# A change to a kernel

A Trainium2 kernel in raw Bass. Each change is traced through the code before it is run; then its result is given, and at the end why.

## The inputs

From the reference program:

~~~python
kernel_name = 'mk_perceiver_d2_seqx_r4_2c8ace'
~~~

The reference program's inputs, by name, type and shape:

~~~text
x: float32 [1, 128, 256]
ctx_768: float32 [1, 12544, 192]
mask_1x1xSxS2_bk0: bool [1, 1, 128, 12544]
L0_xattn_Wq: float32 [256, 256]
L0_xattn_bq: float32 [256]
L0_xattn_Wk: float32 [192, 256]
L0_xattn_bk: float32 [256]
L0_xattn_Wv: float32 [192, 256]
L0_xattn_bv: float32 [256]
L0_xattn_Wo: float32 [256, 256]
L0_xattn_bo: float32 [256]
L0_attn_Wk: float32 [64, 256]
L0_attn_Wv: float32 [64, 256]
L0_attn_Wq: float32 [64, 256]
L0_attn_Wg: float32 [1, 256]
L0_attn_bg: float32 [1]
L0_attn_Wo: float32 [256, 64]
L0_ffn_W1: float32 [1024, 256]
L0_ffn_b1: float32 [1024]
L0_ffn_W2: float32 [256, 1024]
L0_ffn_b2: float32 [256]
L1_xattn_ln_gamma: float32 [256]
L1_xattn_ln_beta: float32 [256]
L1_xattn_Wq: float32 [256, 1024]
L1_xattn_Wkv: float32 [192, 2048]
L1_xattn_Wo: float32 [1024, 256]
L1_xattn_bo: float32 [256]
L1_attn_Wq: float32 [256, 256]
L1_attn_Wk: float32 [256, 256]
L1_attn_Wv: float32 [256, 256]
L1_attn_Wo: float32 [256, 256]
L1_attn_alibi_slopes: float32 [16]
L1_attn_power: float32 [1]
L1_ffn_packed_weight: int32 [16384]
L1_ffn_weight_scale: float32 [1]
L1_ffn_bias: float32 [256]
~~~

## The kernel

This version passes the check below. Parts that the changes do not touch are left out, as marked.

~~~python
from contextlib import ExitStack
import numpy as np
import concourse.bass as bass
from concourse import mybir
F32 = mybir.dt.float32
F32R = mybir.dt.float32r
BF16 = mybir.dt.bfloat16
I32 = mybir.dt.int32
U8 = mybir.dt.uint8
ALU = mybir.AluOpType
ACT = mybir.ActivationFunctionType
AX_X = mybir.AxisListType.X
AX_XY = mybir.AxisListType.XY
P = 128
T = 128
C = 256
CKV = 192
S2 = 12544
H = 16
# ... lines 20 to 25 left out
CH = 896
NCH = S2 // CH
TPC = CH // P
NB = CH // 2
HALVES = 2 * TPC
GROUPS = H // 2
NSUP = NCH // 2
WARM_UP = 4
TURN_WARM = 12
UNIT = 2 * P
NUNIT = S2 // UNIT
OUTER = 7
INNER_UNITS = NUNIT // OUTER
GROUP = 4
GK = GROUP * UNIT
# ... lines 41 to 45 left out
K_ID, K_TRI, K_ONE, K_DIST, K_SEL, K_HEAD = 0, 128, 256, 384, 512, 640
K_PAR = 648
K_COUNT = 650
K_HOT = 714
K_END = 745
R_BV0, R_BO0, R_B2, R_BO1, R_FB = range(5)
# ... lines 52 to 91 stand in the diff
TURNS = ["x0", "o0", "x1", "x2", "x3", "x4", "o4", "x5"]
def turn(tag):
    return TURNS.index(tag) + 1
class Signals(dict):
# ... lines 96 to 101 left out
def perceiver(nc, a, out):
    with ExitStack() as ctx:
        S = Signals(nc, ctx)
        def sb(name, shape, dt=F32):
            return ctx.enter_context(nc.sbuf_tensor(name, shape, dt))
        ps = ctx.enter_context(nc.psum_tensor("ps", [P, 8, 512], F32))
        raw = sb("raw", [P, 2, CH])
        ct = sb("ct", [P, 2, 3, CH], F32R)
        khl = sb("khl", [P, 2, 2, CH], F32R)
        ks = sb("ks", [P, 2 * GROUPS * CH], F32R)
        qp = sb("qp", [P, 2, 2, T], F32R)
        dm = sb("dm", [P, 2, 4, T], F32R)
# ... lines 114 to 118 left out
        pr = sb("pr", [P, 4, 1024])
# ... lines 120 to 123 left out
        wv0 = sb("wv0", [P, 4, C], F32R)
# ... lines 125 to 148 left out
        nsel = sb("nsel", [P, P], F32R)
# ... lines 150 to 155 left out
        cu2 = sb("cu2", [P, H, 2])
# ... lines 157 to 162 left out
        large = sb("large", [P, 1])
        clipf = sb("clipf", [1, 1], I32)
        cnt = sb("cnt", [P, 64])
# ... lines 166 to 169 left out
        wsum = sb("wsum", [P, 2])
# ... lines 171 to 174 left out
        on = sb("on", [P, C])
# ... lines 176 to 197 left out
        fb = wraw_flat[:, 0:512].rearrange("p (h j) -> p h j", h=H)
# ... lines 199 to 208 left out
        ones = con[:, K_ONE:K_ONE + P]
        dist = con[:, K_DIST:K_DIST + P]
        headsel = con[:, K_HEAD:K_HEAD + 8]
        def bank(b, n=1):
            return ps[:, b:b + n, :].rearrange("p b n -> p (b n)")
# ... lines 214 to 217 left out
        def _(sp):
            def load(dst, src, name):
                sp.dma_start(dst, src).then_inc(S[name], 16)
# ... lines 221 to 229 left out
            def load_sum0(c):
                sp.wait_ge(S["e0_lo"], c + 1)
# ... lines 232 to 236 left out
            sp.wait_ge(S["qp"], 1)
            qs_v = qs[:, :].rearrange("p (t g n) -> p t g n", t=2, g=4)
            for slot, part in ((0, qp[:, :, :, :]), (1, qp_lo), (2, qp[:, :, :, :])):
                for g in range(4):
                    sp.dma_start(qs_v[32 * slot:32 * slot + 32, :, g, :].bitcast(F32),
                                 part[32 * g:32 * g + 32].rearrange("p t e q -> p t (e q)").bitcast(F32)
                                 ).then_inc(S["qs_rows"], 16)
            def stack_keys(c, b):
                sp.wait_ge(S["e0_khi"], 4 * c + 4)
                carry_wait()
                sp.wait_ge(S["e0_score"], HALVES * (c + 1))
                for slot, part in ((0, 0), (1, 0), (2, 1)):
                    if slot == 2:
                        carry_wait()
                        sp.wait_ge(S["e0_klo"], 4 * c + 4)
                    for g in range(4):
                        sp.dma_start(ks_v[32 * slot:32 * slot + 32, b, g::4, :].bitcast(F32),
                                     khl[32 * g:32 * g + 32, part, :, :].bitcast(F32)
                                     ).then_inc(S[f"e0_keys{b}"], 16)
            def spread_max(c):
                sp.wait_ge(S["e0_top"], 4 * c + 4)
                carry_wait()
                sp.wait_ge(S["e0_nm"], 16 * c)
                sp.dma_start(rows_d, qs[96:97, :].bitcast(F32)).then_inc(S["e0_row_out"], 16)
                sp.wait_ge(S["e0_row_out"], 16 * c + 16)
                carry_wait()
                sp.wait_ge(S["e0_ok"], HALVES * c)
# ... lines 264 to 285 left out
            for c in range(NCH - 4, NCH - 1):
                stack_keys(c + 1, (c + 1) % 2)
                if c == NCH - 4:
                    sp.wait_ge(S["mask_any"], 1)
# ... lines 290 to 294 left out
            sp.wait_ge(S["e0_nm"], 16 * NCH)
# ... lines 296 to 305 left out
            with sp.Fori(0, NGROUP // 2) as n:
                for b in range(2):
                    with sp.If(ngroups - 2 * n - b > 0):
                        g = 2 * n + b
                        sp.wait_ge(S["m1_split"], g + 1)
                        at = [sp.value_load(sup[0:1, 0, bass.ds(GROUP * g + i, 1)], min_val=0, max_val=NUNIT - 1)
                              for i in range(GROUP)]
                        for i in range(GROUP):
                            part = slice(UNIT * i, UNIT * i + UNIT)
# ... lines 315 to 318 left out
                        for i in range(GROUP):
                            word = b * GK // 4 + i * UNIT // 4
# ... lines 321 to 342 left out
        def _(pool):
            pool.sem_inc(S["e0_lo"], 1)
            pool.sem_inc(S["m1_negm"], 2)
            pool.sem_inc(S["e1_split"], 2)
            def carry_waits(at=2):
# ... lines 348 to 359 left out
            def split_lo0(c, b):
                pool.wait_ge(S["e0_hi"], c + 1)
                pool.wait_ge(S["e0_lo"], c + 1)
                nc.gpsimd.tensor_tensor(ct[:, b, X_AL, :], raw[:, 0, :], ct[:, b, X_AH, :].bitcast(F32),
                                        ALU.subtract).then_inc(S["e0_alo"], 1)
                pool.wait_ge(S["e0_alo"], c + 1)
                nc.gpsimd.tensor_tensor(ct[64:P, b, X_B, :], raw[64:P, 1, :],
                                        ct[64:P, b, X_B, :].bitcast(F32), ALU.subtract
                                        ).then_inc(S["e0_lo"], 1)
            def spread_half(c, b):
# ... lines 370 to 372 left out
                nc.gpsimd.tensor_tensor(dm[:, :, :, :].rearrange("p k j q -> p (k j) q"),
                                        ident.unsqueeze(1).to_broadcast([P, 8, T]),
                                        mr[:, b, 0:8].bitcast(F32).unsqueeze(2).to_broadcast([P, 8, T]), ALU.mult
                                        ).then_inc(S["e0_dm_half"], 1)
            split_lo0(0, 0)
# ... lines 378 to 388 stand in the diff
            while width > 1:
                nc.gpsimd.tensor_tensor(words[:, :, 0:width], words[:, :, 0:width], words[:, :, width:2 * width],
                                        ALU.add).then_inc(S["mask_halved"], 1)
                width, n = width // 2, n + 1
                pool.wait_ge(S["mask_halved"], n)
            nc.gpsimd.memset(ks[96:P, GROUPS * CH:].bitcast(F32), 1.0).then_inc(S["ks_ones"], 1)
# ... lines 395 to 402 stand in the diff
            pool.wait_ge(S["ld_ffw"], 32)
            pool.wait_ge(S["e0_lo"], NCH + 1)
            for n in range(4):
                w, k = ffw[:, 1024 * n:1024 * n + 1024], n // 2
# ... lines 407 to 419 left out
            pool.wait_ge(S["e0_vproj"], TPC * NCH)
# ... lines 421 to 441 left out
            nc.gpsimd.memset(pr[:, 2:4, :], 0.0).then_inc(S["first_zero"], 1)
# ... lines 443 to 445 left out
            with pool.Fori(0, OUTER) as n1:
                with pool.If(total - INNER_UNITS * n1 > 0):
                    with pool.Fori(0, INNER_UNITS) as n0:
                        with pool.If(total - INNER_UNITS * n1 - n0 > 0):
                            n = pool.snap(INNER_UNITS * n1 + n0)
                            for t in range(2):
# ... lines 452 to 467 left out
                                nc.gpsimd.tensor_tensor(cu[64:P, t, X_B, :], ru[64:P, t, 1, :],
                                                        cu[64:P, t, X_B, :].bitcast(F32), ALU.subtract
# ... lines 470 to 474 left out
        def _(act):
            act.sem_inc(S["e0_exp"], 2)
            act.sem_inc(S["m1_split"], 1)
            act.sem_inc(S["e1_v"], 1)
            def transposed(tag, src, dst):
                act.wait_ge(S["turned"], turn(tag))
                nc.scalar.copy(dst, src).then_inc(S["turned_sb"], 1)
            def xnT_copy(tag):
                transposed(tag, ps[:, 0, 0:2 * T], xnT[:, :, :].rearrange("p k t -> p (k t)"))
            act.wait_ge(S["ld_wkv0"], 48)
            for w, i in ((wk0, 0), (wv0, 1)):
                nc.scalar.copy(w[:, W_AH, :], wraw[:, i, 0, :])
# ... lines 487 to 498 stand in the diff
                act.wait_ge(S["e0_kproj"], 4 * c + i + 1)
                nc.scalar.activation(khl[:, 0, t, n * NB:(n + 1) * NB], ps[:, bank_of("K", i), 0:NB], ACT.Identity,
                                     bias=bk0[:, t:t + 1]).then_inc(S["e0_khi"], 1)
            def value_tile(c, b, t):
                act.wait_ge(S["e0_vproj"], TPC * c + t + 1)
                nc.scalar.copy(v17_v[:, b, t, :, 0:D0],
                               ps[:, bank_of("V", t), 0:C].rearrange("p (h d) -> p h d", h=H)).then_inc(S["e0_v"], 1)
            def max_row(c, i):
                act.wait_ge(S["e0_row"], 4 * c + i + 1)
                nc.scalar.copy(qs[96:P, 512 * i:512 * i + 512], ps[96:P, bank_of("R", i), :]).then_inc(S["e0_top"], 1)
            def fall_spread(c):
                act.wait_ge(S["e0_fall"], c + 1)
                act.wait_ge(S["e0_factor"], c)
                nc.scalar.activation(fb, fall[:, :].unsqueeze(2).to_broadcast([P, H, 32]), ACT.Exp
                                     ).then_inc(S["e0_spread"], 1)
            def factor_copy(c):
# ... lines 515 to 580 stand in the diff
                transposed(tag, ps[:, 0, 0:2 * T], onT[:, :, :].rearrange("p k t -> p (k t)"))
            onT_copy("o0")
            xnT_copy("x1")
# ... lines 584 to 586 left out
            nc.scalar.activation(g1[:, 0:1], ps[:, 1, M0:M0 + 1], ACT.Exp, bias=nbg[:, 0:1], scale=-1.0
                                 ).then_inc(S["ga_exp"], 1)
            nc.scalar.copy(on[:, 0:M0], ps[:, 1, 0:M0])
            nc.scalar.copy(onT[0:M0, :, :].rearrange("p k t -> p (k t)"), ps[0:M0, 2, 0:2 * T]
# ... lines 591 to 594 left out
            nc.scalar.activation(xn[:, 0:T], xn[:, 0:T], ACT.Exp).then_inc(S["ga_decay"], 1)
            act.wait_ge(S["ga_reads"], 1)
            nc.scalar.copy(onT[0:M0, 0, :], ps[0:M0, 6, 0:T]).then_inc(S["ga_reads_sb"], 1)
# ... lines 598 to 600 left out
            nc.scalar.copy(wv1[:, W_BH, :], wv1raw[:, 1, :]).then_inc(S["wv1_hi"], 1)
# ... lines 602 to 614 left out
            def group_split(g, b):
# ... lines 616 to 618 left out
                nc.scalar.copy(cg[0:64, b, 1, :], rb[0:64, :]).then_inc(S["m1_split"], 1)
# ... lines 620 to 622 left out
            for i in range(2):
                nc.scalar.copy(asp[:, 0, 1024 * i:1024 * i + 1024], bank(2 * i, 2)).then_inc(S["qa_hi"], 1)
            act.wait_ge(S["qb_ps"], 1)
            nc.scalar.copy(asp[:, 2, :], bank(4, 4)).then_inc(S["qb_hi"], 1)
# ... lines 627 to 630 left out
            for z in range(2):
                act.wait_ge(S["m1_row"], z + 1)
                nc.scalar.copy(asp[64:96, 3, 1024 * z:1024 * z + 1024], bank(2 * z, 2)[64:96, :]).then_inc(S["e1_exp"], 1)
            with act.Fori(0, OUTER) as n1:
                with act.If(total - INNER_UNITS * n1 > 0):
                    with act.Fori(0, INNER_UNITS) as n0:
                        with act.If(total - INNER_UNITS * n1 - n0 > 0):
                            n = act.snap(INNER_UNITS * n1 + n0)
                            for u in range(4):
# ... lines 640 to 644 left out
                                if u % 2 == 0:
# ... lines 646 to 648 left out
                                    nc.scalar.copy(v1[:, t, :], bank(6, 2)).then_inc(S["e1_v"], 1)
                    act.sem_inc(S["carried_act"], 1)
            for k in range(2):
                act.wait_ge(S["o1_ps"], k + 1)
                nc.scalar.copy(pr[:, 0, 512 * k:512 * k + 512], ps[:, 2 + k, :]).then_inc(S["o1_sb"], 1)
# ... lines 654 to 656 left out
            nc.scalar.copy(v17[:, 0:H * 17].rearrange("p (h d) -> p h d", h=H)[:, :, 0:D0],
                           ps[:, 2, 0:C].rearrange("p (h d) -> p h d", h=H)).then_inc(S["sa_kv"], 1)
            for k in range(2):
# ... lines 660 to 663 left out
                nc.scalar.activation(pr[:, k, :], pr[:, k, :], ACT.Ln, bias=expo[:, 1:2]).then_inc(S["sa_ln"], 1)
# ... lines 665 to 671 left out
        def _(dve):
            V = nc.vector
            steps = [0]
            def link(ins):
                steps[0] += 1
                ins.then_inc(S["dve_step"], 1)
                dve.wait_ge(S["dve_step"], steps[0])
# ... lines 679 to 687 left out
            def layernorm(tag, twice=False):
# ... lines 689 to 698 left out
                dve.wait_ge(S["dve_step"], steps[0])
# ... lines 700 to 718 left out
            V.tensor_copy(nsel[:, :], con[:, K_SEL:K_SEL + P]).then_inc(S["nsel"], 1)
# ... lines 720 to 727 left out
            link(V.tensor_copy(qp[:, :, :, :], qp_raw))
            link(V.tensor_tensor(qp_lo, qp_raw, qp[:, :, :, :].bitcast(F32), ALU.subtract))
            dve.sem_inc(S["qp"], 1)
            dve.wait_ge(S["mx0"], 1)
            link(V.tensor_scalar(mr[:, 1, :], mx[:, :], 0.0, -2.0 * CLAMP, ALU.mult, ALU.add))
            V.memset(v17_v[:, 0, :, :, D0], 1.0).then_inc(S["v_ones"], 1)
            V.memset(v17_v[:, 1, :, :, D0], 1.0).then_inc(S["v_ones"], 1)
            def key_block_lo(c, i):
                t, n = i // 2, i % 2
                dve.wait_ge(S["e0_khi"], 4 * c + i + 1)
                V.scalar_tensor_tensor(khl[:, 1, t, n * NB:(n + 1) * NB], ps[:, bank_of("K", i), 0:NB],
                                       bk0[:, t:t + 1], khl[:, 0, t, n * NB:(n + 1) * NB].bitcast(F32),
                                       ALU.add, ALU.subtract).then_inc(S["e0_klo"], 1)
            def unit_max(c, m, n):
                h, half = unit_of(m)[4], unit_of(m)[3]
# ... lines 743 to 749 stand in the diff
                done = 8 * c + 3 * z
                dve.wait_ge(S["e0_red"], UNITS * c + 16 * z + 16)
                V.tensor_tensor(cm[:, part], cu2[:, part, 0], cu2[:, part, 1], ALU.max).then_inc(S["e0_chain"], 1)
                dve.wait_ge(S["e0_chain"], done + 1)
                V.tensor_tensor(mx[:, part], mx[:, part], cm[:, part], ALU.max).then_inc(S["e0_chain"], 1)
                dve.wait_ge(S["e0_chain"], done + 2)
                V.tensor_scalar(mr[:, b, part], mx[:, part], CLAMP, -CLAMP, ALU.min, ALU.max
                                ).then_inc(S["e0_chain"], 1)
                if z == 0:
                    return
                dve.wait_ge(S["e0_chain"], done + 3)
                dve.wait_ge(S["e0_row"], 4 * c + 2 * z)
                V.tensor_tensor(dm[:, :, :, :].rearrange("p k j q -> p (k j) q"),
                                ident.unsqueeze(1).to_broadcast([P, 8, T]),
                                mr[:, b, part].bitcast(F32).unsqueeze(2).to_broadcast([P, 8, T]), ALU.mult
                                ).then_inc(S["e0_dm"], 1)
            def after_maxima(c, b):
                done = 8 * c + 6
                V.tensor_reduce(peak[:, :], mr[:, b, :].bitcast(F32), AX_X, ALU.max, apply_absolute_value=True
                                ).then_inc(S["e0_chain"], 1)
                dve.wait_ge(S["e0_spread"], c)
                V.tensor_tensor(fall[:, :], mr[:, 1 - b, :].bitcast(F32), mr[:, b, :].bitcast(F32), ALU.subtract
                                ).then_inc(S["e0_fall"], 1)
                dve.wait_ge(S["e0_chain"], done + 1)
                dve.wait_ge(S["e0_flag"], c)
                V.tensor_scalar(large[:, :], peak[:, :], 0.9 * CLAMP, None, ALU.is_ge).then_inc(S["e0_chain"], 1)
                dve.wait_ge(S["e0_chain"], done + 2)
                dve.sem_inc(S["e0_large"], 1)
            def clip_flag(c):
                dve.wait_ge(S["e0_flag"], c + 1)
                V.tensor_scalar(clipf[:, :], ps[0:1, bank_of("L", 0), 0:1], 0.5, None, ALU.is_gt
                                ).then_inc(S["e0_clipf"], 1)
# ... lines 782 to 812 stand in the diff
                V.tensor_tensor(ps[:, 4, :], ps[:, 4, :], fs, ALU.mult).then_inc(S["e0_scaled"], 1)
            def clip_half(c, u):
                k, z = HALVES * c + u, u % 2
                s = bank(2 * z, 2)
                if u == 0:
                    dve.wait_ge(S["e0_nm"], 16 * c + 16)
                dve.wait_ge(S["e0_score"], k + 29)
                V.scalar_tensor_tensor(s, nm[:, 1024 * z:1024 * z + 1024], CLAMP, s, ALU.add, ALU.min
                                       ).then_inc(S["clip_min"], 1)
                dve.wait_ge(S["clip_min"], k + 1)
                V.scalar_tensor_tensor(s, nm[:, 1024 * z:1024 * z + 1024], -CLAMP, s, ALU.add, ALU.max
# ... lines 824 to 839 stand in the diff
                                            apply_absolute_value=True).then_inc(S["wsum"], 1)
                if c == 1:
                    dve.wait_ge(S["mask_halved"], 5)
                    words = mflat4[:, :].rearrange("p (u w) -> p u w", w=UNIT // 4)
                    V.tensor_reduce(cnt[:, 0:NUNIT], words[:, :, 0:2], AX_X, ALU.max).then_inc(S["mask_any"], 1)
            dve.wait_ge(S["sums_ps"], 1)
            link(V.tensor_scalar(thr[:, 0:2], ps[:, 5, 2:4], 1.0 / (FF * C), EPS_LN, ALU.mult, ALU.add))
            link(V.tensor_scalar(thr[:, 2:4], thr[:, 0:2], -0.5, None, ALU.mult))
            link(V.tensor_scalar(thr[:, 0:2], thr[:, 0:2], 0.5, None, ALU.mult))
            link(V.tensor_scalar(kept[0:NUNIT, 0:1], ps[0:NUNIT, 5, 4:5], 1.0, None, ALU.min))
# ... lines 850 to 923 left out
            for i in range(2):
                half = slice(4 * i, 4 * i + 4)
# ... lines 926 to 928 left out
                V.tensor_scalar(hT[:, half], hT[:, half], 0.0, None, ALU.max).then_inc(S["ff_hsb"], 1)
# ... lines 930 to 942 left out
            for i in range(2):
                part = slice(1024 * i, 1024 * i + 1024)
# ... lines 945 to 977 left out
            def mask_and_sum(k, u):
# ... lines 979 to 985 left out
                V.tensor_tensor(acc, acc, pr[:, u, :], ALU.add).then_inc(S["e1_sum"], 1)
# ... lines 987 to 1005 left out
            dve.wait_ge(S["dve_step"], steps[0])
# ... lines 1007 to 1038 left out
            for k in range(2):
                half = slice(1024 * k, 1024 * k + 1024)
# ... lines 1041 to 1048 left out
                V.tensor_scalar(sc[:, half], sc[:, half], 0.0, None, ALU.max).then_inc(S["sa_relu"], 1)
            for k in range(2):
                half = slice(1024 * k, 1024 * k + 1024)
                dve.wait_ge(S["sa_ln"], 2 * k + 2)
                V.tensor_tensor(sc[:, half], sc[:, half], sd[:, half], ALU.subtract).then_inc(S["sa_ratio"], 1)
# ... lines 1054 to 1078 left out
        def _(pe):
            mm = nc.tensor.matmul
            pe.sem_inc(S["e0_score"], 28)
# ... lines 1082 to 1089 left out
            def from_xT(dst, xT, w, name):
                for k in range(2):
                    last = mm(dst, xT[:, k, :], w[:, k, :], start=(k == 0), stop=(k == 1))
                last.then_inc(S[name], 1)
            def keep_busy(b, n):
                for _ in range(n):
# ... lines 1096 to 1099 left out
            pe.wait_ge(S["ld_wq0"], 32)
            for t in range(2):
                dst = ps[:, 4, t * T:(t + 1) * T]
                for k in range(2):
# ... lines 1104 to 1136 stand in the diff
                t, r, e, half, h = unit_of(m)
# ... lines 1138 to 1208 stand in the diff
                              ks_v[:, b, gg, t * P:(t + 1) * P], qs[:, gg * 256:gg * 256 + 256],
                              start=True, stop=True)
                last.then_inc(S["e0_score"], 1)
            def weigh0(c, b, u):
                z, t = u % 2, u // 2
                pe.wait_ge(S["e0_exp"], HALVES * c + u + 3)
                pe.wait_ge(S["e0_v"], TPC * c + t + 1)
                for k in range(8):
                    h = 8 * z + k
                    j = h % 4
                    last = mm(ps[32 * j:32 * j + 17, 4, (h // 4) * T:(h // 4 + 1) * T],
                              v17_v[:, b, t, h, :], pr[:, (HALVES * b + u) % 4, k * T:(k + 1) * T],
                              start=False, stop=True, skip_group_check=True)
                last.then_inc(S["e0_pv"], 1)
            pe.wait_ge(S["w0_lo"], 1)
            pe.wait_ge(S["qp"], 1)
# ... lines 1225 to 1251 stand in the diff
               ).then_inc(S["ranks"], 1)
            keep_busy(6, 5)
            pe.wait_ge(S["o0_read"], 1)
            for k in range(4):
# ... lines 1256 to 1262 left out
            from_xT(ps[:, 3, 0:C], onT, wo0, "y")
            pe.wait_ge(S["places"], 1)
            mm(ps[0:1, 7, 384:448], kept[0:NUNIT, 2:3], place[0:NUNIT, :], start=True, stop=True
# ... lines 1266 to 1291 left out
            mm(ps[:, 7, 0:C], onT[0:M0, 0, :], a0wo[:, :], start=True, stop=True).then_inc(S["y"], 1)
# ... lines 1293 to 1295 left out
            pe.wait_ge(S["turned_sb"], turn("x2"))
# ... lines 1297 to 1342 left out
            with pe.Fori(0, QUARTERS) as n1:
                with pe.If(ngroups - 4 * n1 > 0):
                    with pe.Fori(0, 2) as n0:
                        for b in range(2):
                            with pe.If(ngroups - 4 * n1 - 2 * n0 - b > 0):
                                g = pe.snap(4 * n1 + 2 * n0 + b)
                                pe.wait_ge(S["m1_split"], g + 2)
                                for h in range(H):
                                    pe.wait_ge(S["m1_red"], H * g + h + 29)
                                    for j in range(2):
                                        dst = ps[:, 2 * (h % 4) + j, :]
# ... lines 1354 to 1469 left out
def kernel(**inputs):
    import concourse.bacc as bacc
    from concourse.bass_utils import run_bass_kernel_spmd
    def at(name):
        return np.asarray(inputs[name])
    def row(v):
# ... lines 1476 to 1524 left out
~~~

## The check

Each version is built for the chip and then run in the instruction-level simulator with its race detector on. The run must end, and the outputs must be finite and agree with the reference within bounds. A version can fail by a data race, a semaphore race, a deadlock, NaN or inf, wrong values, a read of memory that it has not written, or a refusal by the build. The simulator fills memory that was never written with NaN and refuses most reads of bytes that still belong to an earlier tile. The race detector takes semaphore waits and drains, with what follows from them, as order. Queue order serves between TensorE's matmuls and transposes, except in the row-tile case below; on another engine it does not order a compute instruction's write after an earlier compute instruction's read, whatever the distance. It also counts as data races, when nothing orders them, two engines on one PSUM bank and 32-partition quadrant, reads included; two matmuls from different row tiles of one tiling mode into one bank and quadrant; and two Pool instructions in which different Q7 cores both read or both write the same 16 partitions, the cores being counted from each operand's start partition. A wait on an engine's compute instruction covers its earlier compute instructions. Most reads of SBUF or PSUM bytes last written under another tensor's name are refused, padding included.

## Change 1, to the kernel above

~~~diff
--- before.py
+++ after.py
@@ -52,40 +52,60 @@
 W_AH, W_AL, W_BH, W_BL = range(4)
 X_AH, X_AL, X_B = range(3)
 PAIRS = [(W_AH, X_AH), (W_AL, X_AH), (W_AH, X_AL), (W_BH, X_B), (W_BL, X_B)]
-LIST = [["K0", "F", "K1", "S", "K2", "K3", "W", "m", "m", "m", "V0", "V1", "m", "m", "V2", "V3", "m", "m"]]
-LIST += [["S", "m", "m", "m", "W", "m", "m"]] * 5
-LIST += [["W", "R0", "R1", "V4", "V5", "V6", "R2", "R3", "L", "", "", "S"]]
+ORDER = (
+    "F V V X S S W W m m m V V H H S S m m m W W m m m S S m m m W W m m m S S m m m W W m m m S S m "
+    "m m W W m m m S S m m R R m W W m m K K W W K K V V V R R L _ _ E S S "
+).split()
+EARLY_KEYS, EARLY_UNITS = 4, 0
 UNITS = 2 * H
-def steps():
-    out, n, m = [], 0, 0
-    for items in LIST:
-        row = []
-        for item in items:
-            if item in ("S", "W"):
-                row.append((item, 0, None))
-                continue
-            kind, i = item[:1], int(item[1:] or 0)
-            if kind == "m":
-                i, m = m, m + 1
-            if kind:
-                row.append((kind, i, n))
-            n += 1
-        out.append(row)
-    return out, n
-STEPS, USES = steps()
-BANKS = 3
-USED_BY = {n: (kind, i) for row in STEPS for kind, i, n in row if n is not None}
-assert USES % BANKS == 0
-def use_bank(n):
-    return 5 + n % BANKS
+def order():
+    out, seen, uses = [], dict.fromkeys("SWKVRmHFXEL", 0), 0
+    for word in ORDER:
+        kind = "m" if word[0] == "u" else word[0]
+        ring = 5 + uses % 3
+        uses += word[0] in "mKVRFL_"
+        if kind == "_":
+            continue
+        n = seen[kind]
+        seen[kind] = n + 1
+        if kind == "S":
+            later, i = divmod(n + 2, HALVES)
+            banks = (2 * (i % 2), 2 * (i % 2) + 1)
+        elif kind == "W":
+            later, i, banks = 0, n, ()
+        elif kind == "K":
+            later, i = divmod(n + EARLY_KEYS, 4)
+            later, banks = later + 1, (ring,)
+        elif kind == "m":
+            later, i = divmod(n + EARLY_UNITS, UNITS)
+            later, banks = later + 1, (int(word[1]),) if word[0] == "u" else (ring,)
+        elif kind in "FX":
+            later, i, banks = int(seen["W"] > 0), 0, (ring,) if kind == "F" else ()
+        elif kind == "H":
+            later, i, banks = 2, n, ()
+        else:
+            later, i, banks = 1, n, () if kind == "E" else (ring,)
+        out.append((kind, i, banks, later))
+    assert uses % 3 == 0
+    return out
+STEPS = order()
+USERS = {b: [at for at, step in enumerate(STEPS) if b in step[2]] for b in (0, 1, 2, 3, 5, 6, 7)}
+def done_in(c):
+    return [(at, kind, i, banks, later) for at, (kind, i, banks, later) in enumerate(STEPS)
+            if not isinstance(c, int) or 0 <= c + later < NCH]
+def user_before(c, at, b):
+    users, back = USERS[b], 0
+    k = users.index(at)
+    while not isinstance(c, int) or c - back >= -2:
+        k -= 1
+        if k < 0:
+            k, back = len(users) - 1, back + 1
+        kind, i, _, later = STEPS[users[k]]
+        if not isinstance(c, int) or 0 <= c - back + later < NCH:
+            return kind, i, later - back
+    return None
 def bank_of(kind, i):
-    return use_bank(next(n for n, use in USED_BY.items() if use == (kind, i)))
-def user_before(n):
-    at = n - BANKS
-    while at % USES not in USED_BY:
-        at -= BANKS
-    kind, i = USED_BY[at % USES]
-    return kind, i, at < 0
+    return next(banks[0] for k, n, banks, _ in STEPS if (k, n) == (kind, i))
 def unit_of(m):
     t, r, e, n = m // 16, m % 4, m // 4 % 2, m // 8 % 2
     return t, r, e, n, 8 * t + 2 * r + e
@@ -378,11 +398,11 @@
             pool.wait_ge(S["e0_lo"], 2)
             nc.gpsimd.memset(ks[96:P, 0:GROUPS * CH].bitcast(F32), 1.0).then_inc(S["ks_ones"], 1)
             pool.wait_ge(S["ks_ones"], 1)
+            split_lo0(1, 1)
+            pool.wait_ge(S["e0_lo"], 3)
             pool.wait_ge(S["qs_rows"], 192)
             spread_half(0, 0)
             pool.wait_ge(S["e0_dm_half"], 1)
-            split_lo0(1, 1)
-            pool.wait_ge(S["e0_lo"], 3)
             pool.wait_ge(S["ld_mask"], 16)
             words = mflat4[:, :].rearrange("p (u w) -> p u w", w=UNIT // 4)
             width, n = UNIT // 8, 0
@@ -395,8 +415,8 @@
             pool.wait_ge(S["ks_ones"], 2)
             with pool.Fori(2, NCH, 2) as c:
                 for b in range(2):
+                    split_lo0(c + b, b)
                     spread_half(c + b - 1, 1 - b)
-                    split_lo0(c + b, b)
             spread_half(NCH - 1, 1)
             pool.wait_ge(S["e0_dm_half"], NCH)
             pool.wait_ge(S["thr"], 1)
@@ -487,12 +507,13 @@
                 last = nc.scalar.copy(w[:, W_BH, :], wraw[:, i, 1, :])
             last.then_inc(S["w0_hi"], 1)
             xnT_copy("x0")
-            def split_hi0(c, b, half=None):
-                if half != 1:
+            def split_hi0(c, b, i):
+                if i == 0:
                     act.wait_ge(S["e0_raw"], 48 * (c + 1))
-                    act.wait_ge(S["e0_vproj"], TPC * (c - 1))
+                    if not isinstance(c, int) or c > 1:
+                        act.wait_ge(S["e0_vproj"], TPC * (c - 1))
                     nc.scalar.copy(ct[:, b, X_AH, :], raw[:, 0, :])
-                if half != 0:
+                else:
                     nc.scalar.copy(ct[:, b, X_B, :], raw[:, 1, :]).then_inc(S["e0_hi"], 1)
             def key_block_hi(c, i):
                 t, n = i // 2, i % 2
@@ -515,66 +536,47 @@
                 act.wait_ge(S["e0_factor"], c + 1)
                 act.wait_ge(S["e0_scaled"], c)
                 nc.scalar.copy(fs, ps[:, bank_of("F", 0), :]).then_inc(S["e0_factor_sb"], 1)
-            act.wait_ge(S["e0_raw"], 48)
-            nc.scalar.copy(ct[:, 0, X_AH, :], raw[:, 0, :])
-            nc.scalar.copy(ct[:, 0, X_B, :], raw[:, 1, :]).then_inc(S["e0_hi"], 1)
-            for i in range(4):
-                key_block_hi(0, i)
-            act.wait_ge(S["v_ones"], 2)
-            for t in range(4):
-                value_tile(0, 0, t)
-            act.wait_ge(S["e0_raw"], 96)
-            nc.scalar.copy(ct[:, 1, X_AH, :], raw[:, 0, :])
-            nc.scalar.copy(ct[:, 1, X_B, :], raw[:, 1, :]).then_inc(S["e0_hi"], 1)
-            for i in range(2):
-                max_row(0, i)
-            for t in range(4, TPC):
-                value_tile(0, 0, t)
-            for i in range(2, 4):
-                max_row(0, i)
-            fall_spread(0)
-            def exponentials(c, b, t):
-                for u in (2 * t, 2 * t + 1):
-                    g = HALVES * c + u
-                    act.wait_ge(S["e0_ok"], g + 1)
-                    act.wait_ge(S["e0_score"], g + 29)
-                    act.wait_ge(S["e0_pv"], g + 11)
-                    nc.scalar.activation(pr[:, (HALVES * b + u) % 4, :], bank(2 * (u % 2), 2), ACT.Exp
-                                         ).then_inc(S["e0_exp"], 1)
-            exponentials(0, 0, 0)
-            def chunk0(c, b, i2, nxt=True, split=True):
-                for t in range(TPC):
-                    for kind, i, n in STEPS[t]:
-                        if kind == "S" and t < TPC - 1:
-                            exponentials(c, b, t + 1)
-                        elif kind == "F":
-                            factor_copy(c)
-                        elif not nxt:
-                            continue
-                        elif kind == "S":
-                            fall_spread(c + 1)
-                            exponentials(c + 1, 1 - b, 0)
-                        elif kind == "K":
-                            if i == 0:
-                                act.wait_ge(S[f"e0_keys{b}"], 192 * (i2 + 1))
-                                act.wait_ge(S["e0_head"], UNITS * (c + 1))
-                            key_block_hi(c + 1, i)
-                        elif kind == "V":
-                            if i == 0:
-                                act.wait_ge(S["e0_pv"], HALVES * (c + 1))
-                            value_tile(c + 1, 1 - b, i)
-                        elif kind == "R":
-                            if i % 2 == 0:
-                                act.wait_ge(S["e0_score"], HALVES * (c + 1) + 27 + i // 2)
-                                act.wait_ge(S["e0_row_out"], 16 * (c + 1))
-                            max_row(c + 1, i)
-                    if split and t == 0:
-                        split_hi0(c + 2, b)
+            def exponentials(c, b, u):
+                g = HALVES * c + u
+                act.wait_ge(S["e0_ok"], g + 1)
+                act.wait_ge(S["e0_score"], g + 29)
+                act.wait_ge(S["e0_pv"], g + 11)
+                nc.scalar.activation(pr[:, (HALVES * b + u) % 4, :], bank(2 * (u % 2), 2), ACT.Exp
+                                     ).then_inc(S["e0_exp"], 1)
+            def chunk0(c, b, c2):
+                for at, kind, i, banks, later in done_in(c):
+                    x, xb, x2 = c + later, (b + later) % 2, c2 + (b + later) // 2
+                    if kind == "S":
+                        exponentials(x, xb, i)
+                    elif kind == "F":
+                        factor_copy(x)
+                    elif kind == "E":
+                        fall_spread(x)
+                    elif kind == "H":
+                        split_hi0(x, xb, i)
+                    elif kind == "K":
+                        if i % 2 == 0 and (not isinstance(c, int) or x > 0):
+                            act.wait_ge(S[f"e0_keys{1 - xb}"], 192 * (x2 + xb))
+                            act.wait_ge(S["e0_head"], UNITS * (x - 1) + 8 * i + 16)
+                        key_block_hi(x, i)
+                    elif kind == "V":
+                        if i == 0 and (not isinstance(c, int) or x > 0):
+                            act.wait_ge(S["e0_pv"], HALVES * x)
+                        elif i == 0:
+                            act.wait_ge(S["v_ones"], 2)
+                        value_tile(x, xb, i)
+                    elif kind == "R":
+                        if i % 2 == 0 and (not isinstance(c, int) or x > 0):
+                            act.wait_ge(S["e0_score"], HALVES * x + 27 + i // 2)
+                            act.wait_ge(S["e0_row_out"], 16 * x)
+                        max_row(x, i)
+            chunk0(-2, 0, -1)
+            chunk0(-1, 1, -1)
             with act.Fori(0, (NCH - 2) // 2) as i2:
                 for b in range(2):
                     chunk0(2 * i2 + b, b, i2)
-            chunk0(NCH - 2, 0, NSUP - 1, split=False)
-            chunk0(NCH - 1, 1, NSUP - 1, nxt=False, split=False)
+            chunk0(NCH - 2, 0, NSUP - 1)
+            chunk0(NCH - 1, 1, NSUP - 1)
             act.wait_ge(S["e0_pv"], HALVES * NCH + 14)
             nc.scalar.copy(oacc[:, :, :].rearrange("p a q -> p (a q)"), ps[:, 4, :]).then_inc(S["o0_read"], 1)
             def onT_copy(tag):
@@ -743,7 +745,7 @@
                 if m % 16 == 0:
                     dve.wait_ge(S["e0_chain"], 8 * c)
                 dve.wait_ge(S["e0_head"], UNITS * c + m + 1)
-                V.tensor_reduce(cu2[:, h, half:half + 1], ps[:, use_bank(n), 0:NB], AX_X, ALU.max
+                V.tensor_reduce(cu2[:, h, half:half + 1], ps[:, n, 0:NB], AX_X, ALU.max
                                 ).then_inc(S["e0_red"], 1)
             def half_maxima(c, b, z):
                 part = slice(8 * z, 8 * z + 8)
@@ -782,31 +784,6 @@
                 dve.wait_ge(S["e0_clipf"], c + 1)
                 dve.sem_inc(S["carried_clip"], 1)
                 return dve.value_load(clipf[0:1, 0:1], min_val=0, max_val=1)
-            def prepare(c, b, t, flag):
-                for kind, i, n in STEPS[t]:
-                    if kind == "S" and (t < TPC - 1 or c < NCH):
-                        clip(c - 1 + (t + 1) // TPC, (t + 1) % TPC, flag)
-                    elif c == NCH:
-                        if kind == "K" and i == 1:
-                            rescale(c - 1)
-                    elif kind == "K":
-                        key_block_lo(c, i)
-                        if i == 1 and c > 0:
-                            rescale(c - 1)
-                    elif kind == "m":
-                        unit_max(c, i, n)
-                        if i == 18:
-                            half_maxima(c, b, 0)
-                        if i == UNITS - 1:
-                            half_maxima(c, b, 1)
-                            after_maxima(c, b)
-                    elif kind == "L":
-                        flag = clip_flag(c)
-                        with dve.If(flag < 1):
-                            dve.sem_inc(S["e0_ok"], HALVES)
-                            dve.sem_inc(S["clip_min"], HALVES)
-                            dve.sem_inc(S["clip_max"], HALVES)
-                return flag
             def rescale(c):
                 dve.wait_ge(S["e0_factor_sb"], c + 1)
                 dve.wait_ge(S["e0_pv"], HALVES * c + 14)
@@ -824,16 +801,31 @@
                                        ).then_inc(S["clip_max"], 1)
                 dve.wait_ge(S["clip_max"], k + 1)
                 dve.sem_inc(S["e0_ok"], 1)
-            def clip(c, t, flag):
-                if flag is not None:
-                    with dve.If(flag > 0):
-                        clip_half(c, 2 * t)
-                        clip_half(c, 2 * t + 1)
             flag = None
-            for c in range(-1, NCH):
-                for t in range(TPC):
-                    flag = prepare(c + 1, (c + 1) % 2, t, flag)
-                    if c == NCH - 1 and t == 0:
+            for c in range(-2, NCH):
+                for at, kind, i, banks, later in done_in(c):
+                    ch = c + later
+                    if kind == "S":
+                        with dve.If(flag > 0):
+                            clip_half(ch, i)
+                    elif kind == "K":
+                        key_block_lo(ch, i)
+                    elif kind == "X":
+                        rescale(ch)
+                    elif kind == "m":
+                        unit_max(ch, i, banks[0])
+                        if i == 18:
+                            half_maxima(ch, ch % 2, 0)
+                        if i == UNITS - 1:
+                            half_maxima(ch, ch % 2, 1)
+                            after_maxima(ch, ch % 2)
+                    elif kind == "L":
+                        flag = clip_flag(ch)
+                        with dve.If(flag < 1):
+                            dve.sem_inc(S["e0_ok"], HALVES)
+                            dve.sem_inc(S["clip_min"], HALVES)
+                            dve.sem_inc(S["clip_max"], HALVES)
+                    if c == NCH - 1 and (kind, i) == ("S", 3):
                         dve.wait_ge(S["ld_ffw"], 32)
                         for k in range(2):
                             V.tensor_reduce(wsum[:, k:k + 1], ffw[:, 2048 * k:2048 * k + 2048], AX_X, ALU.add,
@@ -1104,33 +1096,42 @@
                     mm(dst, wq0[:, k, t * P:(t + 1) * P], xnT[:, k, :], start=(k == 0), stop=False)
                 last = mm(dst, wq0[0:1, 2, t * P:(t + 1) * P], ones[0:1, :], start=False, stop=True)
             last.then_inc(S["qs_ps"], 1)
-            def bank_free(c, n):
-                kind, i, earlier = user_before(n)
-                x = c - 1 if earlier else c
-                if kind == "K":
-                    pe.wait_ge(S["e0_klo"], 4 * x + i + 1)
-                elif kind == "F":
-                    pe.wait_ge(S["e0_factor_sb"], c)
-                elif kind == "m":
-                    pe.wait_ge(S["e0_red"], UNITS * x + i + 1)
-                elif kind == "V":
-                    pe.wait_ge(S["e0_v"], TPC * x + i + 1)
-                elif kind == "R":
-                    pe.wait_ge(S["e0_top"], 4 * x + i + 1)
-                elif kind == "L":
-                    pe.wait_ge(S["e0_clipf"], x + 1)
+            def bank_free(c, at, banks):
+                waited = []
+                for b in banks:
+                    user = user_before(c, at, b)
+                    if user is None or user in waited:
+                        continue
+                    waited.append(user)
+                    kind, i, later = user
+                    x = c + later
+                    if kind == "S":
+                        pe.wait_ge(S["e0_exp"], HALVES * x + i + 3)
+                    elif kind == "K":
+                        pe.wait_ge(S["e0_klo"], 4 * x + i + 1)
+                    elif kind == "F":
+                        assert later >= 0
+                        pe.wait_ge(S["e0_factor_sb"], x + 1)
+                    elif kind == "m":
+                        pe.wait_ge(S["e0_red"], UNITS * x + i + 1)
+                    elif kind == "V":
+                        pe.wait_ge(S["e0_v"], TPC * x + i + 1)
+                    elif kind == "R":
+                        pe.wait_ge(S["e0_top"], 4 * x + i + 1)
+                    elif kind == "L":
+                        pe.wait_ge(S["e0_clipf"], x + 1)
             def project0(c, b, i, n):
                 t, half = i // 2, i % 2
                 if i == 0:
                     pe.wait_ge(S["e0_lo"], c + 2)
-                dst = ps[:, use_bank(n), 0:NB]
+                dst = ps[:, n, 0:NB]
                 for j, (w, xx) in enumerate(PAIRS):
                     last = mm(dst, wk0[:, w, t * P:(t + 1) * P], ct[:, b, xx, half * NB:(half + 1) * NB],
                               start=(j == 0), stop=(j == 4))
                 last.then_inc(S["e0_kproj"], 1)
             def values0(c, b, t, n):
                 for j, (w, xx) in enumerate(PAIRS):
-                    last = mm(ps[:, use_bank(n), 0:C], ct[:, b, xx, t * P:(t + 1) * P], wv0[:, w, :],
+                    last = mm(ps[:, n, 0:C], ct[:, b, xx, t * P:(t + 1) * P], wv0[:, w, :],
                               start=(j == 0), stop=(j == 4))
                 last.then_inc(S["e0_vproj"], 1)
             def unit_scores(c, m, n):
@@ -1138,71 +1139,26 @@
                 if m % 16 == 0:
                     pe.wait_ge(S["e0_khi"], 4 * c + 2 * t + 2)
                 part = slice(32 * r, 32 * r + 32)
-                mm(ps[:, use_bank(n), 0:NB], qp[part, t, e, :], khl[part, 0, t, half * NB:(half + 1) * NB],
+                mm(ps[:, n, 0:NB], qp[part, t, e, :], khl[part, 0, t, half * NB:(half + 1) * NB],
                    start=True, stop=True).then_inc(S["e0_head"], 1)
             def minus_max_row(c, i, n):
                 if i // 2 == 0:
                     pe.wait_ge(S["e0_dm_half"], c + 1)
                 else:
                     pe.wait_ge(S["e0_dm"], c + 1)
-                mm(ps[:, use_bank(n), :], nsel[:, :], dm[:, i % 2, :, :].rearrange("p j q -> p (j q)"),
+                mm(ps[:, n, :], nsel[:, :], dm[:, i % 2, :, :].rearrange("p j q -> p (j q)"),
                    start=True, stop=True).then_inc(S["e0_row"], 1)
             def factors(c, n):
                 pe.wait_ge(S["e0_spread"], c + 1)
                 for k in range(4):
-                    last = mm(ps[:, use_bank(n), k * T:(k + 1) * T], fb[:, 4 * k:4 * k + 4, :].rearrange("p h j -> p (h j)"),
+                    last = mm(ps[:, n, k * T:(k + 1) * T], fb[:, 4 * k:4 * k + 4, :].rearrange("p h j -> p (h j)"),
                               ident, start=True, stop=True)
                 last.then_inc(S["e0_factor"], 1)
             def large_sum(c, n):
                 pe.wait_ge(S["e0_large"], c + 1)
-                mm(ps[:, use_bank(n), 0:1], ones, large[:, :], start=True, stop=True).then_inc(S["e0_flag"], 1)
-            def tile(c, b, count, t, ones=2):
-                for z in range(2):
-                    if t == 0:
-                        pe.wait_ge(S["ks_ones"], ones)
-                        pe.wait_ge(S[f"e0_keys{b}"], 192 * count)
-                        pe.wait_ge(S["e0_top"], 4 * c + 2 * z + 2)
-                    scores0(c, b, 2 * t + z)
-            def weigh_tile(c, b, t):
-                if t == 0:
-                    pe.wait_ge(S["e0_scaled"], c + 1)
-                for z in range(2):
-                    weigh0(c, b, 2 * t + z)
-            def step0(c, b, count, t, first=False, only=None):
-                x, xb = c + 1, 1 - b
-                for kind, i, n in STEPS[t]:
-                    if kind == "S" and not first:
-                        if t < TPC - 1:
-                            tile(c, b, count, t + 1)
-                        elif only is None:
-                            tile(c + 1, 1 - b, count + b, 0)
-                    elif kind == "W" and not first:
-                        weigh_tile(c, b, t)
-                    elif kind not in "SW":
-                        prepare(x, xb, kind, i, n, first, only)
-            def prepare(c, b, kind, i, n, first, only):
-                if only and kind not in only or first and kind == "F":
-                    return
-                if not (first and n < BANKS):
-                    if first and user_before(n)[0] == "F":
-                        pass
-                    else:
-                        bank_free(c, n)
-                if kind == "K":
-                    project0(c, b, i, n)
-                elif kind == "F":
-                    factors(c - 1, n)
-                elif kind == "m":
-                    unit_scores(c, i, n)
-                elif kind == "V":
-                    values0(c, b, i, n)
-                elif kind == "R":
-                    minus_max_row(c, i, n)
-                elif kind == "L":
-                    large_sum(c, n)
+                mm(ps[:, n, 0:1], ones, large[:, :], start=True, stop=True).then_inc(S["e0_flag"], 1)
             def scores0(c, b, u):
                 z, t = u % 2, u // 2
-                pe.wait_ge(S["e0_exp"], HALVES * c + u + 1)
                 for k in range(4):
                     gg = 4 * z + k
                     last = mm(ps[:, 2 * z + k // 2, (k % 2) * 256:(k % 2) * 256 + 256],
@@ -1225,27 +1181,51 @@
             pe.wait_ge(S["zero"], 1)
             mm(ps[:, 4, :], zero[:, 0:P], zero[:, :], start=True, stop=True).then_inc(S["e0_pv"], 14)
             pe.wait_ge(S["nsel"], 1)
-            for t in range(TPC):
-                step0(-1, 1, None, t, first=True)
-            pe.wait_ge(S["qs_rows"], 192)
-            tile(0, 0, 1, 0, ones=1)
+            def chunk0(c, b, c2):
+                for at, kind, i, banks, later in done_in(c):
+                    x, xb, x2 = c + later, (b + later) % 2, c2 + (b + later) // 2
+                    bank_free(c, at, banks)
+                    if kind == "S":
+                        if i < 2:
+                            first = isinstance(c, int) and x == 0
+                            if first:
+                                pe.wait_ge(S["qs_rows"], 192)
+                            pe.wait_ge(S["ks_ones"], 1 if first else 2)
+                            pe.wait_ge(S[f"e0_keys{xb}"], 192 * (x2 + 1))
+                            pe.wait_ge(S["e0_top"], 4 * x + 2 * i + 2)
+                        scores0(x, xb, i)
+                    elif kind == "W":
+                        if i == 0:
+                            pe.wait_ge(S["e0_scaled"], x + 1)
+                        weigh0(x, xb, i)
+                    elif kind == "K":
+                        project0(x, xb, i, banks[0])
+                    elif kind == "F":
+                        factors(x, banks[0])
+                    elif kind == "m":
+                        unit_scores(x, i, banks[0])
+                    elif kind == "V":
+                        values0(x, xb, i, banks[0])
+                    elif kind == "R":
+                        minus_max_row(x, i, banks[0])
+                    elif kind == "L":
+                        large_sum(x, banks[0])
+                    if isinstance(c, int) and c == NCH - 1 and (kind, i) == ("W", 3):
+                        pe.wait_ge(S["e0_red"], UNITS * NCH)
+                        pe.wait_ge(S["e0_top"], 4 * NCH)
+                        pe.wait_ge(S["e0_v"], TPC * NCH)
+                        pe.wait_ge(S["e0_clipf"], NCH)
+                        pe.wait_ge(S["mask_any"], 1)
+                        mm(ps[0:NUNIT, 5, 4:5], cnt[:, 0:NUNIT], ones[:, 0:1], start=True, stop=True)
+                        pe.wait_ge(S["wsum"], 2)
+                        mm(ps[:, 5, 2:4], ones, wsum[:, :], start=True, stop=True).then_inc(S["sums_ps"], 1)
+            chunk0(-2, 0, -1)
+            chunk0(-1, 1, -1)
             with pe.Fori(0, (NCH - 2) // 2) as i2:
                 for b in range(2):
-                    for t in range(TPC):
-                        step0(2 * i2 + b, b, i2 + 1, t)
-            for t in range(TPC):
-                step0(NCH - 2, 0, NSUP, t)
-            for t in range(TPC):
-                step0(NCH - 1, 1, NSUP, t, only="F")
-                if t == 1:
-                    pe.wait_ge(S["e0_red"], UNITS * NCH)
-                    pe.wait_ge(S["e0_top"], 4 * NCH)
-                    pe.wait_ge(S["e0_v"], TPC * NCH)
-                    pe.wait_ge(S["e0_clipf"], NCH)
-                    pe.wait_ge(S["mask_any"], 1)
-                    mm(ps[0:NUNIT, 5, 4:5], cnt[:, 0:NUNIT], ones[:, 0:1], start=True, stop=True)
-                    pe.wait_ge(S["wsum"], 2)
-                    mm(ps[:, 5, 2:4], ones, wsum[:, :], start=True, stop=True).then_inc(S["sums_ps"], 1)
+                    chunk0(2 * i2 + b, b, i2)
+            chunk0(NCH - 2, 0, NSUP - 1)
+            chunk0(NCH - 1, 1, NSUP - 1)
             pe.wait_ge(S["thr"], 1)
             mm(ps[0:NUNIT, 7, 256:257], tri[0:NUNIT, 0:NUNIT], kept[0:NUNIT, 0:1], start=True, stop=True)
             mm(ps[0:1, 7, 258:259], kept[0:NUNIT, 0:1], ones[0:NUNIT, 0:1], start=True, stop=True
~~~

### Trace

1. Hunks.
- H1: flat ORDER; STEPS holds (kind, i, banks, later); ring banks 5 to 7, S banks 0 to 3.
- H2, H3: Pool runs split_lo0 before spread_half (ct, raw, dm; e0_lo, e0_dm_half).
- H4: split_hi0 in halves i = 0, 1.
- H5: ScalarE chunk0 from STEPS, c = -2 to 13; new K waits on e0_keys, e0_head.
- H6 to H8: VectorE loop from done_in; clip per half; rescale at X.
- H9 to H11: PE bank_free by user_before; the e0_exp wait leaves scores0; new chunk0; sums matmuls at ("W", 3).

2. Parsing ORDER. NCH = 14, TPC = 7, HALVES = 14, UNITS = 32. Counts: m = 3 + 4×6 + 3 + 2 + 1 + 3, where after "H H" there are three full groups "S S m m m W W m m m", a fourth split across the strings, then "S S m m R R m W W m m". Recount: 3 + 4×6 + 2 + 1 + 2 = 32, equal to UNITS. S: 2 + 8 + 2 + 2 = 14. W: 2 + 8 + 2 + 2 = 14. V = 2 + 2 + 3 = 7, K = 4, R = 4.
Uses: F 1, V 7, m 32, K 4, R 4, L 1, blanks 2 = 51 = 3×17; the assert holds.
Ring by use: F u0 (5), V0 6, V1 7, m0-2 5,6,7, V2 5, V3 6, m3 u8 (7) to m28 u33 (5), R0 u34 (6), R1 7, m29 5, m30 6, m31 7, K0 5, K1 6, K2 7, K3 5, V4 6, V5 7, V6 5, R2 6, R3 7, L u48 (5).
Later values: K is divmod(n+4, 4) = (1, n), so later 2; m, V, R, L, E later 1; F, X later 0 (no W seen); H later 2; S gives i = 2..13 with later 0, then i = 0, 1 with later 1.
At c = -2 only H(0) and K(0) run. The assert for F: its next user V..., bank 5 goes F then m0, so later − back = 0.

3. VectorE flag. At c = -1 the S steps with later 0 are skipped, L(0) sets flag before S0, S1 of chunk 0. At c = 13 flag is from L(13) in c = 12. `flag` is never None at an If.

4. bank_free. S2 of chunk c: previous user S0, later 1, back 1, x = c; wait e0_exp ≥ 14c+3, the old `HALVES*c+u+1` with u = 2. For S0 of chunk 0: S12 is invalid for c = -1, and backwards nothing valid, None; the old wait of 1 was met by the initial 2. F at c = 0: previous L, later 1−1 = 0, e0_clipf ≥ 1. V0(0) at c = -1 on bank 6: back to c = -2, R2, V4 invalid, K1(0) valid, wait e0_klo ≥ 2. m0(0) on bank 5: F(-1) invalid, back to K3(0), e0_klo ≥ 4. In the loop V0 waits on R2, x = c. At c = 12 V4 skips K1(14) and waits on m30. These close.

5. Is khl still read when K(x) overwrites it? K(x) runs in iteration x−2 after m of x−1. K0, K1 write t = 0: wait e0_head ≥ 32(x−1)+16; K2, K3: +32. Those cover units 0-15 and 16-31. The stack DMAs: wait `e0_keys{1-xb}` ≥ 192(x2+xb). x = 1: keys0 ≥ 192, stack of chunk 0. x = 2 (c = 0, b = 0, x2 = 1): keys1 ≥ 192, chunk 1. x = 3 (c = 1, b = 1: xb = 1, x2 = 1): keys0 ≥ 384, chunk 2. Each is stack_keys(x−1), both parts. key_block_lo follows through e0_khi. Covered.

6. Can stack_keys(x−1) finish by then? It needs khi and klo of x−1 (iteration x−3) and e0_score ≥ 14x, offset 28, so 14(x−2) scores: chunks up to x−3, finished at S13 of iteration x−3. Available early. SP order among load, stack_keys and spread_max is mostly in left-out lines 264-285 and cannot be traced.

7. Split chain. H(x) in iteration x−2 waits e0_raw ≥ 48(x+1) and e0_vproj ≥ 7(x−1): V of chunk x−2, done in iteration x−3. load_sum0(x) waits e0_lo ≥ x+1, split_lo0(x−1), whose last wait chain covers e0_hi. ct[b] readers K(x−2) precede V6(x−2) in PE order. K0(x) waits e0_lo ≥ x+2, split_lo0(x), same iteration after H. V(x) comes after K(x) on PE. H(1) at c = -1 writes ct[:,1], first use, no wait needed.

8. Pool order. Loop: split_lo0(x), then spread_half(x−1). spread_half(x−1) feeds R0(x−1), in iteration x−2, before K0(x); H(x) stands earlier in that iteration on ScalarE. So Pool needs split_lo0(x) before R0(x−1). H(x) follows V3(x−1), S2, S3 of x−2; none needs spread_half(x−1). Prologue: split_lo0(1) needs H(1) in c = -1, after V0-3(0); then qs_rows, spread_half(0), R0(0). No cycle in printed lines. K0(1) in c = -1 needs keys0 ≥ 192, independent of R.

9. dm. R0, R1(x) read dm after e0_dm_half. half_maxima z = 1 rewrites dm after `e0_row ≥ 4c+2`, at m31, which now follows R0, R1 on PE; met. R2, R3 wait e0_dm. spread_half's waits (lines 370-372) are left out. half_maxima z = 0 at m18 needs e0_red ≥ 32c+16, met; R0 sits after m28.

10. qs rows 96+. max_row(x, 0) waits e0_score ≥ 14x+27, 14(x−1)+13 scores, S12 of x−1. In ORDER the last S pair before "R R" is n = 10, 11, i = 12, 13. PE has issued them before R0; met. S12 (z = 0) reads qs columns 0:1024, which R0, R1 overwrite. R2 waits +28, S13. On ScalarE exponentials S12, S13 precede max_row. x = 0 skips; row 96 writes are disjoint from the qs_rows DMAs (0:96). S0(x) waits e0_top 4x+2, S1 4x+4.

11. Exponentials and pv. exp g waits e0_pv ≥ g+11 (offset 14): W up to g−4. S0, S1 of c+1 follow W12, W13; S2 needs W12 of the previous chunk. W0 needs e0_scaled ≥ c+1: X(c) needs factor_sb and e0_pv ≥ 14c+14, both earlier. For g = 0..3 the pv wait needs the zero matmul, issued before chunk0(-2). V0(x) waits e0_pv ≥ 14x, W of chunks through x−2, the readers of v17[xb].

12. VectorE cycle with flag > 0: clip S2(c) comes after X(c), and PE issues S2 before W0. clip_half u = 0 waits e0_nm from spread_max after R3. F(c) needs E(c), previous iteration; E waits e0_factor ≥ c. cu2 reuse at m0 and m16 keeps the e0_chain wait of the old order; m18 still triggers z = 0. mr and fall order is unchanged.

13. Tail. ("W", 3) at c = 13 writes bank 5; the last user is F(13), read by factor_copy. W0 waited e0_scaled ≥ 14, which follows e0_factor_sb ≥ 14. wsum is reduced at S3, before W3 needs it; VectorE reaches it after S3's clip. Bank 4 (wq0 result) and bank 0 uses are unmoved. Row-tiled unit_scores into one bank are separated by e0_red waits.

14. Weighing. Every printed wait resolves and counts match. The riskiest new access is K(x) overwriting khl an iteration earlier, closed by the e0_keys and e0_head waits. The remaining risk is the unseen SP order; a deadlock there is possible but not shown. The forecast is a pass.

Verdict before the run: it passes the check (chance of passing: 66 in 100).

### Result

The version failed with a data race.

~~~text
RaceCondition: Serialization hazard (Pool instruction with Q7 core 0 reading SBUF partitions 64-79 then Pool instruction with Q7 core 4 reading SBUF partitions 64-79): the earlier instruction is Pool instruction #24 and engine Pool is only synchronized with Pool instructions through #23 when the current instruction issues; two Q7 cores both reading, or both writing, the same 16 SBUF partitions at the same time can corrupt data and hang the Pool engine (seen on trn2 hardware). Make the Pool engine wait for the earlier instruction's completion before it issues the current one.
Earlier instruction:
I-770 :  PL TensorTensor wait:S[e0_alo]>=R[Pool_tmp_764] out=[dt.float32r@ct_set+345856:[[5376, 64], [1, 896]]] in=[dt.float32@raw_set+115584:[[1792, 64], [1, 896]], dt.float32@ct_set+345856:[[5376, 64], [1, 896]]] op=AluOpType.subtract  update:S[e0_lo]++1
Current instruction:
I-781 :  PL TensorTensor wait:S[e0_row]>=R[Pool_tmp_778] out=[dt.float32@pause_set+2:[[4, 128], [1, 1]]] in=[dt.float32@pause_set+1:[[4, 128], [1, 1]], dt.float32@pause_set+1:[[4, 128], [1, 1]]] op=AluOpType.add 
~~~

## Trying a fix

The earlier instruction, I-770, waits on e0_alo and raises e0_lo: it is the second subtraction of split_lo0, on partitions 64:P. Cores are counted from the operand's start, so core 0 reads 64-79. The current one, I-781, waits on e0_row and reads pause on all 128 partitions, so core 4 reads 64-79; it likely stands in spread_half's left-out lines. Before H3, spread_half(x) followed split_lo0(x), and its maxima came from keys projected after e0_lo reached x + 2, which likely ordered it. H3 puts split_lo0(x) before spread_half(x - 1), whose inputs need only the previous split. Pool must wait for the split itself. e0_lo starts at 1, so split_lo0(c + b) ends at c + b + 2. A wait in the loop suffices: the prologue's split_lo0(1, 1) kept its wait for 3.

~~~diff
--- before.py
+++ after.py
@@ -417,4 +417,5 @@
                 for b in range(2):
                     split_lo0(c + b, b)
+                    pool.wait_ge(S["e0_lo"], c + b + 2)
                     spread_half(c + b - 1, 1 - b)
             spread_half(NCH - 1, 1)
~~~

The wait covers both subtractions before any instruction of spread_half issues. The next split opens on all 128 partitions, with the same cores as spread_half, and its upper half already waits on e0_alo. Only Pool raises e0_lo, so the count is reached without help from another engine and no cycle is added. The first c = 2 needs 4: 1 plus three splits. The remaining risk is a second fault in the reordered steps or in the left-out SP order. Chance of passing: 77 in 100.

The patched version passed the check.

The run confirms that the added wait closes the reported race and that no second fault was behind it in the simulator; the patched version was not run on a chip. It cures the fault with real order, and keeps the new order of split and spread. It gives up the overlap of `spread_half` with the end of the split before it. That I-781 stands in `spread_half` remains a guess at left-out lines.

## Why change 1 failed

The deciding rule is the check's: two Pool instructions in which different Q7 cores both read or both write the same 16 partitions need order, even when they touch different tensors, and the cores are counted from each operand's start partition. The message reports corruption and hangs on trn2.

The trace in hindsight. Step 8 visited the swapped Pool order but tested it only for deadlock and was content with "No cycle in printed lines." It did not ask which Pool instruction now follows the `ct[64:P, ...]` subtract, although the check lists the Q7 rule.

The printed code pointed to the gap, though the waits inside `spread_half` are left out. The prologue follows `split_lo0(0, 0)` with a wait for `e0_lo` ≥ 2 and `split_lo0(1, 1)` with a wait for 3; the failing loop has no such wait, and the patched version supplies it. The old loop had none either, but there the next `spread_half` was that of the same chunk. The printed `dm` multiply in `spread_half` covers all 128 partitions. Step 8 itself placed `spread_half(x−1)` before K0(x), and K0(x) holds the PE's wait for `split_lo0(x)`, so a wait on the work of chunk x−1 that comes before K0(x) does not cover that split.

Step 14 therefore misnamed the riskiest access as the `khl` overwrite. It also took the unseen SP order for the remaining risk, but the patched version passed with that order unchanged. The arguments of steps 5 and 6 on that overwrite hold.

To carry over. When a change reorders Pool instructions, list each new pair, neighbours or not, and the partitions at which their operands start. Where different Q7 cores would both read or both write the same 16 partitions, as with starts at 64 and 0 here, find a wait or a drain, direct or through another engine, that covers the earlier one's completion for that trip's index.
